# Two-layer transformer decoder with three attention forms and quantised feed-forward

A Trainium2 kernel in raw Bass, and a series of changes to it. Each change is traced through the code, then its result is given.

`attention_part` runs self-attention as 64 steps, 16 heads by 4 batch pairs, with weights and activations split into high and low halves whose products are summed in PSUM. `prepare_part` projects cross-attention keys and values, quantises three weights to NF4 levels and two to ternary, and uses the eight PSUM banks as `pv`. `streams_part` carries four batch elements at a time through the remaining layers in two rounds, stream `s` owning banks `2 * s` and `2 * s + 1`. Each part gives every engine its own program, and explicit semaphores, counted up by the producer and waited on by the consumer, order every shared buffer, including reuse between two vector instructions.

## The inputs

The reference program's inputs, by name, type and shape:

~~~text
x: float32 [8, 256, 256]
ctx_2048: float32 [8, 64, 256]
mask_BxS2_ff1: float32 [8, 64]
mask_BxS2_bk0: bool [8, 64]
L0_attn_w_qkv: float32 [256, 6144]
L0_attn_w_o: float32 [2048, 256]
L0_xattn_Wq: float32 [256, 256]
L0_xattn_bq: float32 [256]
L0_xattn_Wk: float32 [256, 256]
L0_xattn_bk: float32 [256]
L0_xattn_Wv: float32 [256, 256]
L0_xattn_bv: float32 [256]
L0_xattn_Wqf: float32 [64, 16]
L0_xattn_Wkf: float32 [64, 16]
L0_xattn_Wo: float32 [256, 256]
L0_xattn_bo: float32 [256]
L0_ffn_weight1: bfloat16 [704, 256]
L0_ffn_weight2: bfloat16 [704, 256]
L0_ffn_weight3: bfloat16 [256, 704]
L1_xattn_norm_w: float32 [256]
L1_xattn_wq: float32 [256, 256]
L1_xattn_wk: float32 [256, 256]
L1_xattn_wv: float32 [256, 256]
L1_xattn_wo: float32 [256, 256]
L1_xattn_wg: float32 [256, 256]
L1_ffn_c_fc: float32 [256, 1024]
L1_ffn_c_proj: float32 [256, 1024]
~~~

## The kernel

This version passes the check below. Parts that the changes do not touch are left out, as marked.

~~~python
from contextlib import ExitStack
import numpy as np
import concourse.bass as bass
from concourse import mybir
F32 = mybir.dt.float32
F16 = mybir.dt.float16
BF16 = mybir.dt.bfloat16
I32 = mybir.dt.int32
ALU = mybir.AluOpType
ACT = mybir.ActivationFunctionType
AX = mybir.AxisListType
RMAX = bass.bass_isa.ReduceOp.max
RADD = bass.bass_isa.ReduceOp.add
P = 128
B, S, D = 8, 256, 256
KT = D // P
ST = S // P
NT = B * ST
H, DH = 16, 128
M = 64
XH, XD = 16, 16
FD = 64
FF = 704
FFT = (FF + P - 1) // P
RB = 88
FR = FF // RB
F2 = 1024
F2T = F2 // P
SPLIT_TOP = 64.0
ROUND = 12582912.0
LN_EPS = 1e-5
NEG = -1e30
NP = 4
STREAMS = 4
def _bf16(x):
    u = np.asarray(x, np.float32).view(np.uint32).astype(np.uint64)
    return ((u + 0x7FFF + ((u >> 16) & 1)) & 0xFFFF0000).astype(np.uint32).view(np.float32)
def nf4_steps():
# ... lines 39 to 45 left out
def pair_matmuls(nc, out, lhs, rhs, first, last):
    nc.tensor.matmul(out, lhs[0], rhs[0], start=first, stop=False)
    nc.tensor.matmul(out, lhs[0], rhs[1], start=False, stop=False)
    return nc.tensor.matmul(out, lhs[1], rhs[0], start=False, stop=last)
class Shared:
    pass
def attention_part(nc, g, block):
    ctx = ExitStack()
    sb = lambda n, s, d=F32: ctx.enter_context(nc.sbuf_tensor(n, s, d))
    ps = lambda n, s, d=F32: ctx.enter_context(nc.psum_tensor(n, s, d))
    sem = g.sem
    STEPS = H * NP
    TP = NT // NP
    NPAIR = 2 * S
    FIRST, BODY = 3, 2 * NP
    ROUNDS = (STEPS - FIRST) // BODY
# ... lines 62 to 121 left out
    class Step:
        def __init__(self, i, c):
            self.i, self.c = i, c % BODY
            self.u, self.p, self.par = self.c // NP, self.c % NP, self.c % 2
    def run(eng, step):
        for i in range(FIRST):
            step(i, i, i // NP, (i // NP + 1) // 2)
        with eng.Fori(0, ROUNDS) as r:
            base = eng.snap(r * BODY)
            hbase = eng.snap(r * 2)
            for k in range(FIRST, FIRST + BODY):
                step(base + k, k, hbase + k // NP, r + (k // NP + 1) // 2)
        for i in range(FIRST + ROUNDS * BODY, STEPS + 2):
            step(i, i, i // NP, (i // NP + 1) // 2)
    def known(i):
        return isinstance(i, int)
    def runs(i, back):
        return not known(i) or 0 <= i - back < STEPS
    def preps(i, c, k):
        return c % NP == k and (not known(i) or i // NP + 1 < H) and runs(i, 0)
    w_q = g.wqkv_d.rearrange("(k p) (s h e) -> s h p k e", p=P, s=3, e=DH)
    w_vt = g.wqkvt_d.rearrange("(s h e) d -> s h e d", s=3, e=DH)
    w_o = g.w_o_d.rearrange("(h e) d -> h e d", e=DH)
    @block.sync
    def _(sp):
        for b in range(NP):
            sp.dma_start(g.X[:, TP * b:TP * (b + 1), :],
                         g.x_tiles[:, TP * b:TP * (b + 1), :]).then_inc(g.x_loaded[b], 16)
        def load_head(h, u):
            for s in range(2):
                src = w_q[s, h] if known(h) else w_q[s, bass.ds(h, 1)].squeeze(0)
                sp.dma_start(wst[:, u, s, :].rearrange("p (k e) -> p k e", k=KT), src).then_inc(w_loaded[u], 16)
            src = w_vt[2, h] if known(h) else w_vt[2, bass.ds(h, 1)].squeeze(0)
            sp.dma_start(wst[:, u, 2, :], src).then_inc(w_loaded[u], 16)
            src = w_o[h] if known(h) else w_o[bass.ds(h, 1)].squeeze(0)
            sp.dma_start(wst[:, u, 3, :], src).then_inc(w_loaded[u], 16)
        load_head(0, 0)
        load_head(1, 1)
        for dst, src in g.small_loads:
            sp.dma_start(dst, src).then_inc(g.late_loads, 16)
        sp.wait_ge(g.late_loads, 16 * len(g.small_loads))
        with sp.Fori(1, H // 2) as r:
            for u in range(2):
                sp.wait_ge(wlo_ready, r * 2 - 1 + u)
                load_head(r * 2 + u, u)
    @block.gpsimd
    def _(pool):
        pool.wait_ge(g.consts_ready, 1)
        pool.wait_ge(veps_ready, 1)
        nc.gpsimd.tensor_tensor(rstd[:, :], rstd[:, :], g.neg_half[:, 0:NT], ALU.pow).then_inc(rstd_ready, 1)
        pool.wait_ge(amax_ready, 1)
        nc.gpsimd.partition_all_reduce(amall[:, 0, :], amax[:, 0, :], P, RMAX).then_inc(amall_ready, 1)
        pool.wait_ge(amax_ready, 2)
        nc.gpsimd.partition_all_reduce(amall[:, 1, :], amax[:, 1, :], P, RMAX).then_inc(amall_ready, 1)
        with pool.Fori(1, H // 2) as r:
            for u in range(2):
                pool.wait_ge(amax_ready, r * 2 + u + 1)
                pool.sem_inc(pool_turn, 1)
                nc.gpsimd.partition_all_reduce(amall[:, u, :], amax[:, u, :], P, RMAX).then_inc(amall_ready, 1)
    @block.scalar
    def _(act):
        def split_hi(u):
            for s in range(4):
                last = nc.scalar.activation(whi[:, u, s, :], wst[:, u, s, :], ACT.Copy, scale=wsc[:, u, s:s + 1])
            last.then_inc(whi_ready, 1)
        for t in range(NT):
            act.wait_ge(xnt_full, t + 1)
            nc.scalar.activation(xnh[:, :, t * P:(t + 1) * P],
                                 qk_ps[t % 2][:, 0:KT * P].rearrange("p (k n) -> p k n", k=KT),
                                 ACT.Copy).then_inc(xnh_ready, 1)
        act.wait_ge(w_loaded[0], 64)
        act.wait_ge(wscale_ready, 1)
        split_hi(0)
        act.wait_ge(m_full, 1)
        nc.scalar.activation(mhi[:, 0], m_ps[:, :, :], ACT.Copy, scale=1.0 / SPLIT_TOP).then_inc(mhi_ready, 1)
        def step(i, c, h, nth):
            st = Step(i, c)
            if runs(i, 0):
                for s in range(2):
                    act.wait_ge(qk_full, i * 2 + s + 1)
                    nc.scalar.activation(qkh[:, st.par, s, :], qk_ps[s][:, :], ACT.Copy).then_inc(qkhi_ready, 1)
            if runs(i, 1):
                s1 = Step(i, c - 1)
                act.wait_ge(nbias_ready, i)
                for t in range(TP):
                    last = nc.scalar.activation(prob[:, s1.par, t, :], sc_ps[t // ST][:, t % ST, :], ACT.Exp,
                                                bias=nbias[:, t:t + 1], scale=unscale[:, s1.u, 0:1],
                                                accum_out=rowsum[:, s1.par, t:t + 1])
                last.then_inc(exp_ready, 1)
            if preps(i, c, 1):
                act.wait_ge(wscale_ready, h + 2)
                split_hi((st.u + 1) % 2)
            if preps(i, c, 3):
                act.wait_ge(m_full, h + 2)
                nc.scalar.activation(mhi[:, (st.u + 1) % 2], m_ps[:, :, :], ACT.Copy,
                                     scale=1.0 / SPLIT_TOP).then_inc(mhi_ready, 1)
        run(act, step)
    @block.vector
    def _(dve):
# ... lines 221 to 229 left out
        def absmax(u):
            nc.vector.tensor_reduce(amax[:, u, :], wst[:, u], AX.X, ALU.max,
                                    apply_absolute_value=True).then_inc(amax_ready, 1)
        def scales(u, h):
# ... lines 234 to 241 left out
            nc.vector.tensor_scalar(unscale[:, u, 0:1], unscale[:, u, 1:2],
                                    float(DH) ** -0.5 / SPLIT_TOP ** 2, None, ALU.mult).then_inc(unscale_ready, 1)
            nc.vector.tensor_scalar(unscale[:, u, 2:3], unscale[:, u, 2:3], 1.0 / SPLIT_TOP, None,
                                    ALU.mult).then_inc(unscale_ready, 1)
# ... lines 246 to 248 left out
        def split_lo(u):
            for s in range(4):
                last = nc.vector.scalar_tensor_tensor(out=wlo[:, u, s, :], in0=wst[:, u, s, :],
                                                      scalar=wsc[:, u, s:s + 1], in1=whi[:, u, s, :],
                                                      op0=ALU.mult, op1=ALU.subtract)
            last.then_inc(wlo_ready, 1)
        def value_out_lo(u):
            nc.vector.scalar_tensor_tensor(out=mlo[:, u].rearrange("p k d -> p (k d)"),
                                           in0=m_ps[:, :, :].rearrange("p k d -> p (k d)"),
                                           scalar=1.0 / SPLIT_TOP,
                                           in1=mhi[:, u].rearrange("p k d -> p (k d)"),
                                           op0=ALU.mult, op1=ALU.subtract).then_inc(mlo_ready, 1)
# ... lines 261 to 265 left out
        def normalise(t):
            if t >= 2:
                dve.wait_ge(xnt_full, t - 1)
            nc.vector.tensor_scalar(xn[:, t % 2, :], g.X[:, t, :], mv[:, t, 0:1], rstd[:, t:t + 1],
                                    ALU.subtract, ALU.mult).then_inc(xn_ready, 1)
        def xn_lo(t):
            dve.wait_ge(xnh_ready, t + 1)
            nc.vector.tensor_tensor(xnl[:, :, t * P:(t + 1) * P],
                                    qk_ps[t % 2][:, 0:KT * P].rearrange("p (k n) -> p k n", k=KT),
                                    xnh[:, :, t * P:(t + 1) * P], ALU.subtract).then_inc(xnl_ready, 1)
# ... lines 276 to 346 left out
        def value_out(u):
            for k in range(KT):
                last = pair_matmuls(nc, m_ps[:, k, :],
                                    (whi[:, u, 2, k * P:(k + 1) * P], wlo[:, u, 2, k * P:(k + 1) * P]),
                                    (whi[:, u, 3, :], wlo[:, u, 3, :]), True, True)
            last.then_inc(m_full, 1)
# ... lines 353 to 409 left out
def prepare_part(nc, g, block):
    ctx = ExitStack()
    sb = lambda n, s, d=F32: ctx.enter_context(nc.sbuf_tensor(n, s, d))
    sem = g.sem
    levels, starts = nf4_steps()
    BLK = 64
    NBLK = FF * D // BLK
    R3 = FF // BLK
    ctxt = sb("ctx_t", [P, KT, B * M])
    wk0 = sb("wk0_t", [P, KT, D])
    wv0 = sb("wv0_t", [P, KT, D])
    wk1 = sb("wk1_t", [P, KT, D])
    wv1 = sb("wv1_t", [P, KT, D])
    bdk = sb("feature_k", [P, XH // KT, FD])
    bk0 = sb("bk0", [P, KT])
    bv0 = sb("bv0", [P, D])
    keep0 = sb("keep0", [P, NP])
    k0t = sb("k0_t", [P, KT, B * M])
    vaug = sb("v_aug", [P, NP, 2, XH, XD + 1])
    kp = sb("k_prime", [P, NP, KT, XH // KT * FD])
    maski = sb("mask_words", [P, B * M], I32)
    wf = sb("nf4_flat", [RB, 3, FR * D], BF16)
    w3 = sb("nf4_w3", [P, KT, FF], BF16)
    s1 = sb("nf4_s1", [RB, 3, 32], BF16)
    srow = sb("nf4_row_sum", [RB, 3])
    sall = sb("nf4_sum", [RB, 3])
    mean = sb("nf4_mean", [RB, 3], BF16)
    cen = sb("nf4_centered", [RB, 3, 32], BF16)
    cabs = sb("nf4_centered_max", [RB, 3])
    rec3 = sb("nf4_rec3", [RB, 3])
    qf = sb("nf4_qf", [RB, 3], BF16)
    rqf = sb("nf4_rqf", [RB, 3])
    qs = sb("nf4_q", [RB, 3, 32], BF16)
# ... lines 443 to 452 left out
    w3d = sb("nf4_w3_ordered", [P, KT, FR, RB], BF16)
    tf = [sb("c_fc", [P, KT, F2]), sb("c_proj_t", [P, F2T, D])]
    tsum = sb("ternary_sum", [P, 2])
    tall = sb("ternary_all", [P, 2])
    trec = sb("ternary_rec", [P, 2])
    pv = g.PS
    loads = sem("prep_loads")
    loads_n = sem("nf4_loads")
    loads_t = sem("ternary_loads")
    k0_full, k0_ready = sem("k0_full"), sem("k0_ready")
    v0_full, vaug_ready, vaug_clear = sem("v0_full"), sem("vaug_ready"), sem("vaug_clear")
    k1_full, k1_ready = sem("k1_full"), sem("k1_ready")
    v1_full, v1_ready = sem("v1_full"), sem("v1_ready")
    kp_full, kp_ready = sem("kp_full"), sem("kp_ready")
    kv_full, kv_ready = sem("kv_full"), sem("kv_ready")
    mask_ready = sem("mask_ready")
    v1_clear, kv0_clear = sem("v1_clear"), sem("kv0_clear")
    nf = sem("nf4_step")
    nsum_ready, nall_ready = sem("nf4_sum_ready"), sem("nf4_all_ready")
    rep_out, rep_in = sem("nf4_rep_out"), sem("nf4_rep_in")
    nf4_ready = sem("nf4_ready")
    wt_full, wt_ready = sem("wt_full"), sem("wt_ready")
    tsum_ready, tall_ready, tern = sem("tsum_ready"), sem("tall_ready"), sem("ternary_step")
    NF_REP = 14
    @block.sync
    def _(sp):
        view = lambda a: a.rearrange("(k p) n -> p k n", p=P)
        flat = lambda a: a.rearrange("r c -> (r c)").rearrange("(r c) -> r c", r=RB)
        for n, a in enumerate((g.w1_d, g.w2_d, g.w3_d)):
            sp.dma_start(wf[:, n, :], flat(a)).then_inc(loads_n, 16)
        sp.dma_start(w3[:, :, :], view(g.w3_d)).then_inc(loads_n, 16)
        for t, a in ((ctxt, g.ctx_t), (wk0, g.wk0_d), (wv0, g.wv0_d), (wk1, g.wk1_d), (wv1, g.wv1_d)):
            sp.dma_start(t[:, :, :], view(a)).then_inc(loads, 16)
        sp.dma_start(bdk[:, :, :], g.bdk_d.rearrange("p (h f) -> p h f", f=FD)).then_inc(loads, 16)
        sp.dma_start(bk0[:, :], g.bk0_d).then_inc(loads, 16)
        sp.dma_start(bv0[:, :], g.bv0_d.partition_broadcast(P)).then_inc(loads, 16)
        sp.dma_start(keep0[:, :], g.keep0_d).then_inc(loads, 16)
        sp.dma_start(maski[:, :], g.mask1_d.partition_broadcast(P)).then_inc(loads, 16)
        sp.dma_start(tf[0][:, :, :], view(g.c_fc_d)).then_inc(loads_t, 16)
        sp.dma_start(tf[1][:, :, :], view(g.c_proj_d)).then_inc(loads_t, 16)
        sp.wait_ge(nf, NF_REP)
        sp.dma_start(g.scratch[0].rearrange("(r c) -> r c", r=RB), s1[:, 2, :]).then_inc(rep_out, 16)
        sp.dma_start(g.scratch[1].rearrange("(r c) -> r c", r=RB), rep[:, 2, :]).then_inc(rep_out, 16)
        sp.wait_ge(rep_out, 32)
        sp.dma_start(s13[:, :, :], g.scratch[0].rearrange("(k p j) -> p k j", p=P, j=R3)).then_inc(rep_in, 16)
        sp.dma_start(rep3[:, :, :], g.scratch[1].rearrange("(k p j) -> p k j", p=P, j=R3)).then_inc(rep_in, 16)
    @block.gpsimd
    def _(pool):
        pool.wait_ge(nsum_ready, 1)
        nc.gpsimd.partition_all_reduce(sall[:, :], srow[:, :], RB, RADD).then_inc(nall_ready, 1)
        pool.wait_ge(tsum_ready, 2)
        nc.gpsimd.partition_all_reduce(tall[:, :], tsum[:, :], P, RADD).then_inc(tall_ready, 1)
    @block.scalar
    def _(act):
        act.wait_ge(loads, 160)
        for m in range(KT):
            act.wait_ge(k0_full, m + 1)
            nc.scalar.activation(k0t[:, m, :], pv[:, m, :], ACT.Identity, bias=bk0[:, m:m + 1]).then_inc(k0_ready, 1)
        for m in range(KT):
            act.wait_ge(k1_full, m + 1)
            nc.scalar.activation(g.k1t[:, m, :], pv[:, 4 + m, :], ACT.Copy).then_inc(k1_ready, 1)
        for b in range(B):
            act.wait_ge(v1_full, b // 2 * 2 + 2)
            for a in range(2):
                rows = slice(a * M, (a + 1) * M)
                last = nc.scalar.activation(
                    g.v1[rows, b].rearrange("p (j a e) -> p j a e", a=2, e=XD)[:, :, a, :],
                    pv[rows, b // 2, (b % 2) * D:(b % 2 + 1) * D].rearrange("p (j a e) -> p j a e", a=2, e=XD)[:, :, a, :],
                    ACT.Copy)
            last.then_inc(v1_ready, 1)
        for w in range(4):
            act.wait_ge(wt_full, w + 1)
            nc.scalar.activation(g.w12t[:, w // KT, w % KT, :], pv[:, w, :].bitcast(BF16)[:, 0:FF],
                                 ACT.Copy).then_inc(wt_ready, 1)
        act.wait_ge(wt_full, 6)
        for k in range(FFT):
            rows = min(P, FF - k * P)
            last = nc.scalar.activation(g.w3t[0:rows, k, :],
                                        pv[0:rows, 4 + k // 3, :].bitcast(BF16)[:, k % 3 * D:(k % 3 + 1) * D], ACT.Copy)
        last.then_inc(wt_ready, 1)
        act.wait_ge(wt_ready, 5)
        act.wait_ge(v1_ready, B)
        act.wait_ge(k1_ready, KT)
    @block.vector
    def _(dve):
        count = [0]
        def chain(instruction):
            count[0] += 1
            instruction.then_inc(nf, 1)
            return count[0]
        def after_chain():
            dve.wait_ge(nf, count[0])
        nc.vector.memset(vaug[:, :, :, :, :], 0.0).then_inc(vaug_clear, 1)
        nc.vector.memset(g.v1[:, :, :], 0.0).then_inc(v1_clear, 1)
        nc.vector.memset(g.kv0[:, :, :, :], 0.0).then_inc(kv0_clear, 1)
        dve.wait_ge(loads_n, 64)
        chain(nc.vector.tensor_reduce(s1[:, :, :], wf[:, :, :].rearrange("p n (b w) -> p n b w", w=BLK), AX.X, ALU.max,
                                      apply_absolute_value=True))
# ... lines 551 to 563 left out
        chain(nc.vector.tensor_scalar(qf[:, :], rec3[:, :], 128.0, None, ALU.mult))
        after_chain()
        chain(nc.vector.reciprocal(rqf[:, :], qf[:, :]))
        chain(nc.vector.tensor_tensor(qs[:, :, :], cen[:, :, :], qf[:, :].unsqueeze(2).broadcast_to([RB, 3, 32]), ALU.mult))
        after_chain()
        chain(nc.vector.tensor_scalar(qr[:, :, :], qs[:, :, :], ROUND, None, ALU.add))
        after_chain()
        chain(nc.vector.tensor_scalar(qr[:, :, :], qr[:, :, :], -ROUND, -128.0, ALU.add, ALU.max))
        after_chain()
        chain(nc.vector.tensor_scalar(qr[:, :, :], qr[:, :, :], 127.0, None, ALU.min))
        after_chain()
        chain(nc.vector.tensor_tensor(qs[:, :, :], qr[:, :, :], rqf[:, :].unsqueeze(2).broadcast_to([RB, 3, 32]), ALU.mult))
        after_chain()
        chain(nc.vector.tensor_tensor(rep[:, :, :], qs[:, :, :], mean[:, :].unsqueeze(2).broadcast_to([RB, 3, 32]), ALU.add))
        assert count[0] == NF_REP
        after_chain()
        chain(nc.vector.tensor_tensor(sc[0][:, :].rearrange("p (b w) -> p b w", w=BLK),
                                      wf[:, 0:2, :].rearrange("p n (b w) -> p (n b) w", w=BLK),
                                      rs1[:, 0:2, :].rearrange("p n b -> p (n b)").unsqueeze(2).broadcast_to([RB, 64, BLK]),
                                      ALU.mult))
        after_chain()
        chain(nc.vector.tensor_scalar(sc[0][:, :], sc[0][:, :], -1.0, None, ALU.max))
        dve.wait_ge(loads, 160)
        dve.wait_ge(vaug_clear, 1)
        for a in range(2):
            rows = slice(a * M, (a + 1) * M)
            nc.vector.memset(vaug[rows, :, a, :, XD:XD + 1], 1.0).then_inc(vaug_ready, 1)
            for p in range(NP):
                dve.wait_ge(v0_full, NP)
                nc.vector.tensor_tensor(vaug[rows, p, a, :, 0:XD],
                                        pv[rows, 2 + p // 2, p % 2 * D:(p % 2 + 1) * D].rearrange("p (h e) -> p h e", e=XD),
                                        bv0[rows, :].rearrange("p (h e) -> p h e", e=XD), ALU.add).then_inc(vaug_ready, 1)
        for p in range(NP):
            for k in range(KT):
                dve.wait_ge(kp_full, p * KT + k + 1)
                nc.vector.tensor_scalar(kp[:, p, k, :], pv[:, 4 + (p * KT + k) % 4, :], 0.0, keep0[:, p:p + 1],
                                        ALU.max, ALU.mult).then_inc(kp_ready, 1)
        dve.wait_ge(kv0_clear, 1)
        for p in range(NP):
            dve.wait_ge(kv_full, p + 1)
            for a in range(2):
                rows = slice(a * FD, (a + 1) * FD)
                for b in range(2):
                    for q in range(2):
                        last = nc.vector.tensor_copy(
                            g.kv0[rows, 2 * p + b, 4 * q:4 * q + 4, a * (XD + 1):(a + 1) * (XD + 1)],
                            pv[rows, p % 2 * 2 + q, 0:4 * 2 * 34].rearrange("p (j b c) -> p j b c", j=4, b=2)
                            [:, :, b, a * (XD + 1):(a + 1) * (XD + 1)])
            last.then_inc(kv_ready, 1)
        nc.vector.tensor_copy(g.maskf[:, :, :], maski[:, :].rearrange("p (b m) -> p b m", m=M)).then_inc(mask_ready, 1)
        dve.wait_ge(mask_ready, 1)
        nc.vector.tensor_reduce(g.anykey[:, :], g.maskf[:, :, :], AX.X, ALU.max).then_inc(mask_ready, 1)
        dve.wait_ge(mask_ready, 2)
        nc.vector.tensor_scalar(g.maskf[:, :, :], g.maskf[:, :, :], -NEG, NEG, ALU.mult, ALU.add).then_inc(mask_ready, 1)
        dve.wait_ge(loads_t, 32)
        for n in range(2):
            nc.vector.tensor_reduce(tsum[:, n:n + 1], tf[n][:, :, :], AX.XY, ALU.add,
                                    apply_absolute_value=True).then_inc(tsum_ready, 1)
        dve.wait_ge(tall_ready, 1)
        nc.vector.tensor_scalar(g.tscale[:, :], tall[:, :], 1.0 / (D * F2), 1e-5, ALU.mult, ALU.max).then_inc(tern, 1)
        dve.wait_ge(tern, 1)
        nc.vector.reciprocal(trec[:, :], g.tscale[:, :]).then_inc(tern, 1)
        dve.wait_ge(tern, 2)
        nc.vector.tensor_scalar(g.tscale255[:, :], g.tscale[:, 1:2], 1.0 / 255.0, None, ALU.mult).then_inc(tern, 1)
        for n in range(2):
            nc.vector.tensor_scalar(tf[n][:, :, :], tf[n][:, :, :], trec[:, n:n + 1], ROUND, ALU.mult,
                                    ALU.add).then_inc(tern, 1)
        for n in range(2):
            dve.wait_ge(tern, 4 + n)
            nc.vector.tensor_scalar(tf[n][:, :, :], tf[n][:, :, :], -ROUND, -1.0, ALU.add, ALU.max).then_inc(tern, 1)
        for n in range(2):
            dve.wait_ge(tern, 6 + n)
            nc.vector.tensor_scalar((g.t1, g.t2)[n][:, :, :], tf[n][:, :, :], 1.0, None, ALU.min).then_inc(tern, 1)
        dve.wait_ge(rep_in, 32)
        chain(nc.vector.reciprocal(rs13[:, :, :], s13[:, :, :]))
        after_chain()
        chain(nc.vector.tensor_tensor(sc[1][:, :].rearrange("p (b w) -> p b w", w=BLK),
                                      w3[:, :, :].rearrange("p k (b w) -> p (k b) w", w=BLK),
                                      rs13[:, :, :].rearrange("p k j -> p (k j)").unsqueeze(2)
                                      .broadcast_to([P, KT * R3, BLK]), ALU.mult))
        after_chain()
        chain(nc.vector.tensor_scalar(sc[1][:, :], sc[1][:, :], -1.0, None, ALU.max))
        after_chain()
        def nearest_level(x, rows, cols):
            order = [(i, ALU.is_ge, levels[i], pos, ALU.max) for i in range(8, 16)]
            order += [(i, ALU.is_lt, levels[i - 1], neg, ALU.min) for i in range(7, 0, -1)]
            made = []
            for j, (i, compare, level, acc, pick) in enumerate(order):
                first = i in (8, 7)
                into = acc if first else part[j % 2]
                if i == 7:
                    after_chain()
                made.append(chain(nc.vector.tensor_scalar(into[0:rows, 0:cols], x, starts[i - 1], level, compare, ALU.mult)))
                if not first:
                    dve.wait_ge(nf, made[-1])
                    made.append(chain(nc.vector.tensor_tensor(acc[0:rows, 0:cols], acc[0:rows, 0:cols],
                                                              into[0:rows, 0:cols], pick)))
            after_chain()
            chain(nc.vector.tensor_tensor(pos[0:rows, 0:cols], pos[0:rows, 0:cols], neg[0:rows, 0:cols], ALU.add))
            after_chain()
        nearest_level(sc[0][:, :], RB, 2 * FR * D)
        nc.vector.tensor_tensor(sc[0][:, :].rearrange("p (b w) -> p b w", w=BLK),
                                pos[0:RB, :].rearrange("p (b w) -> p b w", w=BLK),
                                rep[:, 0:2, :].rearrange("p n b -> p (n b)").unsqueeze(2).broadcast_to([RB, 64, BLK]),
# ... lines 668 to 675 left out
        for k in range(KT):
            nc.vector.tensor_copy(w3d[:, k, :, :],
                                  sc[1][:, k * FF:(k + 1) * FF].rearrange("p (r c) -> p c r", c=FR)).then_inc(nf4_ready, 1)
        dve.wait_ge(mask_ready, 3)
        dve.wait_ge(tern, 9)
        dve.wait_ge(kv_ready, NP)
    @block.tensor
    def _(pe):
        pe.wait_ge(loads, 160)
        def project(out, w, m, cols, done):
            for k in range(KT):
                last = nc.tensor.matmul(out, w[:, k, m * P:(m + 1) * P], ctxt[:, k, cols], start=k == 0, stop=k == KT - 1)
            last.then_inc(done, 1)
        for m in range(KT):
            project(pv[:, m, :], wk0, m, slice(0, B * M), k0_full)
        for p in range(NP):
            for k in range(KT):
                last = nc.tensor.matmul(pv[:, 2 + p // 2, p % 2 * D:(p % 2 + 1) * D], ctxt[:, k, p * P:(p + 1) * P],
                                        wv0[:, k, :], start=k == 0, stop=k == KT - 1)
            last.then_inc(v0_full, 1)
        for m in range(KT):
            project(pv[:, 4 + m, :], wk1, m, slice(0, B * M), k1_full)
        pe.wait_ge(k0_ready, KT)
        pe.wait_ge(k1_ready, KT)
        for p in range(NP):
            for k in range(KT):
# ... lines 702 to 704 left out
                nc.tensor.matmul(pv[:, 4 + n % 4, :], k0t[:, k, p * P:(p + 1) * P],
                                 bdk[:, :, :].rearrange("p h f -> p (h f)"), start=True, stop=True).then_inc(kp_full, 1)
        pe.wait_ge(vaug_ready, 2 * (NP + 1))
        pe.wait_ge(kp_ready, NP * KT)
        for p in range(NP):
            if p >= 2:
# ... lines 711 to 716 left out
            last.then_inc(kv_full, 1)
        pe.wait_ge(kv_ready, NP)
        pe.wait_ge(v1_clear, 1)
        for b in range(B):
            for a in range(2):
                for k in range(KT):
                    last = nc.tensor.matmul(pv[a * M:(a + 1) * M, b // 2, b % 2 * D:(b % 2 + 1) * D],
                                            ctxt[:, k, b * M:(b + 1) * M], wv1[:, k, :], start=k == 0, stop=k == KT - 1)
            last.then_inc(v1_full, 1)
        pe.wait_ge(v1_ready, B)
        pe.wait_ge(nf4_ready, 1)
# ... lines 728 to 744 left out
def streams_part(nc, g, block):
    ctx = ExitStack()
    R = range(STREAMS)
    sb = lambda n, sh, d=F32: [ctx.enter_context(nc.sbuf_tensor(f"{n}_{s}", sh, d)) for s in R]
    sem = g.sem
    ROUNDS = B // STREAMS
    HK = XH // KT
# ... lines 752 to 764 left out
    PA = [g.PS[:, 2 * s, :] for s in R]
    PB = [g.PS[:, 2 * s + 1, :] for s in R]
# ... lines 767 to 779 left out
    def norm_sems(name):
        return {k: sem(f"{name}_{k}") for k in ("stats", "mv", "veps", "rstd", "xn", "xt_full", "xt_ready", "added")}
# ... lines 782 to 808 left out
    def numbers(eng, it):
        return [eng.snap(it * STREAMS + (s + 1)) for s in R]
    def tile_numbers(eng, it):
        half = FFT // 2
        return [[eng.snap(it * (half * STREAMS) + (q * STREAMS + s + 1)) for s in R] for q in range(half)]
    @block.sync
    def _(sp):
        for s in R:
            sp.sem_inc(out_free[s], 16)
        with sp.Fori(0, ROUNDS) as it:
            n = numbers(sp, it)
            for s in R:
                sp.wait_ge(ter["added"], n[s])
                sp.dma_start(g.out_tiles[:, bass.ds((it * STREAMS + s) * ST, ST), :], xs[s][:, :, :]).then_inc(
                    out_free[s], 16)
        for s in R:
            sp.wait_ge(out_free[s], 16 * (ROUNDS + 1))
    @block.gpsimd
    def _(pool):
        with pool.Fori(0, ROUNDS) as it:
            n = numbers(pool, it)
            for ln in order:
                for s in R:
                    pool.wait_ge(ln["veps"], n[s])
                    nc.gpsimd.tensor_tensor(rstd[s][:, :], rstd[s][:, :], g.neg_half[:, 0:ST], ALU.pow).then_inc(
                        ln["rstd"], 1)
                if ln is lin:
                    for s in R:
                        pool.wait_ge(lin["xn"], n[s])
                        nc.gpsimd.tensor_tensor(xs[s][:, :, :], xs[s][:, :, :], g.bo0[:, :, :], ALU.add).then_inc(
                            bias_added, 1)
    @block.scalar
    def _(act):
        def copy_xt(ln, n):
            for s in R:
                act.wait_ge(ln["xt_full"], n[s])
                nc.scalar.activation(xt[s][:, :, :], tiles(PA[s]), ACT.Copy).then_inc(ln["xt_ready"], 1)
        def copy_ot(full, ready, bank, n):
            for s in R:
                act.wait_ge(full, n[s])
                nc.scalar.activation(ot[s][:, :, :], tiles(bank[s]), ACT.Copy).then_inc(ready, 1)
        def hi_half(ln, done, n):
            for s in R:
                act.wait_ge(ln["xt_full"], n[s])
                nc.scalar.activation(xh[s], tiles(PA[s]), ACT.Copy).then_inc(done, 1)
        with act.Fori(0, ROUNDS) as it:
# ... lines 855 to 885 left out
            for s in R:
                act.wait_ge(mem["xt_full"], n[s])
                for k in range(KT):
                    last = nc.scalar.activation(xt[s][:, k, :], tiles(PA[s])[:, k, :], ACT.Copy,
                                                scale=g.normw[:, k:k + 1])
                last.then_inc(mem["xt_ready"], 1)
            for s in R:
# ... lines 893 to 897 left out
            for t in range(ST):
                for s in R:
                    act.wait_ge(mem_sub[t], n[s])
                    nc.scalar.activation(prob[s], prob[s], ACT.Exp).then_inc(mem_exp[t], 1)
                for s in R:
                    act.wait_ge(mem_pt_full[t], n[s])
                    nc.scalar.activation(pt[s], g.PS[:, 2 * s:2 * s + 2, :].rearrange("p b n -> p (b n)"),
                                         ACT.Copy).then_inc(mem_pt[t], 1)
            copy_ot(mem_ot_full, mem_ot, PB, n)
            hi_half(ter, ter_hi, n)
            for t in range(ST):
                for s in R:
                    act.wait_ge(ter_max[t], n[s])
                    nc.scalar.activation(hid[s], g.PS[:, 2 * s:2 * s + 2, :].rearrange("p b n -> p (b n)"), ACT.Relu,
                                         scale=g.tscale[:, 0:1]).then_inc(ter_relu[t], 1)
                    act.wait_ge(ter_relu[t], n[s])
                    nc.scalar.activation(hid[s], hid[s], ACT.Square).then_inc(ter_sq[t], 1)
                for s in R:
                    act.wait_ge(ter_nt_full[t], n[s])
                    nc.scalar.activation(numt[s], PA[s].bitcast(F16), ACT.Copy).then_inc(ter_nt[t], 1)
    @block.vector
    def _(dve):
        def norm_in(before, ln, n):
            for s in R:
                dve.wait_ge(before, n[s])
# ... lines 923 to 944 left out
        def lo_half(hi, ln, n):
            for s in R:
                dve.wait_ge(hi, n[s])
                nc.vector.tensor_tensor(xl[s], tiles(PA[s]), xh[s], ALU.subtract).then_inc(ln["xt_ready"], 1)
        def add_bank(full, bank, ln, n):
            for s in R:
                dve.wait_ge(full, n[s])
                nc.vector.tensor_tensor(xs[s][:, :, :], xs[s][:, :, :], tiles(bank[s]), ALU.add).then_inc(ln["added"], 1)
        def own(sem_, n, s):
            dve.wait_ge(sem_, n[s])
# ... lines 955 to 1103 left out
    def _(pe):
# ... lines 1105 to 1120 left out
        def features_first(out, w, x):
            for m in range(KT):
                for k in range(KT):
                    last = nc.tensor.matmul(tiles(out)[:, m, :], w[:, k, m * P:(m + 1) * P], x[:, k, :],
                                            start=k == 0, stop=k == KT - 1)
            return last
        def tokens_first(out, x, w):
            for t in range(ST):
                for k in range(KT):
                    last = nc.tensor.matmul(tiles(out)[:, t, :], x[:, k, t * P:(t + 1) * P], w[:, k, :],
                                            start=k == 0, stop=k == KT - 1)
            return last
        with pe.Fori(0, ROUNDS) as it:
# ... lines 1134 to 1136 left out
            for s in R:
                pe.wait_ge(lin["xt_ready"], n[s])
                features_first(PB[s], g.wq0, xt[s]).then_inc(lin_q_full, 1)
            for j in range(4):
                for s in R:
# ... lines 1142 to 1160 left out
            for s in R:
                pe.wait_ge(lin_ot, n[s])
                tokens_first(PB[s], ot[s], g.wo0).then_inc(lin_out, 1)
            turn_xn(ffn, n)
            for m in range(FFT):
# ... lines 1166 to 1206 left out
            for s in R:
                pe.wait_ge(mem["xt_ready"], n[s])
                features_first(PB[s], g.wq1, xt[s]).then_inc(mem_q_full, 1)
            for s in R:
                tokens_first(PA[s], xt[s], g.wg1).then_inc(mem_g_full, 1)
            for t in range(ST):
                for s in R:
# ... lines 1214 to 1237 left out
            for s in R:
                pe.wait_ge(mem_ot, n[s])
                tokens_first(PA[s], ot[s], g.wo1).then_inc(mem_out, 1)
            turn_xn(ter, n)
            for t in range(ST):
                for s in R:
# ... lines 1244 to 1248 left out
                    for hf in range(2):
                        for k in range(KT):
                            for half, x in enumerate((xh[s], xl[s])):
                                last = nc.tensor.matmul((PA, PB)[hf][s], x[:, k, t * P:(t + 1) * P],
                                                        g.t1[:, k, hf * 512:(hf + 1) * 512],
                                                        start=k == 0 and half == 0, stop=k == KT - 1 and half == 1)
                    last.then_inc(ter_h_full[t], 1)
                for s in R:
                    pe.wait_ge(ter_n[t], n[s])
                    for j in range(F2T):
                        last = nc.tensor.transpose(PA[s].bitcast(F16)[:, j * P:(j + 1) * P], num[s][:, j * P:(j + 1) * P],
                                                   g.identh[:, :])
                    last.then_inc(ter_nt_full[t], 1)
                for s in R:
                    pe.wait_ge(ter_nt[t], n[s])
                    for j in range(F2T):
                        last = nc.tensor.matmul(PB[s][:, 0:D], numt[s][:, j * P:(j + 1) * P], g.t2[:, j, :],
                                                start=j == 0, stop=j == F2T - 1)
                    last.then_inc(ter_out[t], 1)
    ctx.close()
def decoder(nc, a, out):
    g = Shared()
    ctx = ExitStack()
    for name, ap in a.items():
        g.__dict__[name] = ap
    sb = lambda n, s, d=F32: ctx.enter_context(nc.sbuf_tensor(n, s, d))
    part_sems = []
    def part_sem(name):
        part_sems.append(nc.alloc_semaphore(name=name))
        return part_sems[-1]
    def end_of_part():
        nc.clear_and_free_semaphores(part_sems)
        part_sems.clear()
        nc.all_engine_barrier()
    g.sem = part_sem
    g.x_tiles = a["x_d"].rearrange("b (t p) d -> p (b t) d", p=P)
    g.out_tiles = out.rearrange("b (t p) d -> p (b t) d", p=P)
    g.scratch = nc.dram_tensor("block_scales", [2, FF * D // 64], BF16, kind="Internal").ap()
# ... lines 1287 to 1290 left out
    g.neg_half = sb("neg_half", [P, NT])
    g.kv0 = sb("kv0", [P, B, XH // 2, 34])
    g.k1t = sb("k1_t", [P, KT, B * M])
    g.v1 = sb("v1", [P, B, D])
    g.maskf = sb("mask_bias", [P, B, M])
    g.anykey = sb("any_key", [P, B])
    g.w12t = sb("w12_t", [P, 2, KT, FF], BF16)
    g.w3t = sb("w3_t", [P, FFT, D])
    g.t1 = sb("ternary1", [P, KT, F2], F16)
    g.t2 = sb("ternary2_t", [P, F2T, D], F16)
    g.tscale = sb("ternary_scale", [P, 2])
    g.tscale255 = sb("ternary_scale_255", [P, 1])
    g.small_loads = []
    for name, shape in (("wq0", [P, KT, D]), ("wo0", [P, KT, D]), ("wq1", [P, KT, D]), ("wo1", [P, KT, D]),
                        ("wg1", [P, KT, D])):
        t = sb(name, shape)
        g.small_loads.append((t[:, :, :], a[name + "_d"].rearrange("(k p) n -> p k n", p=P)))
        g.__dict__[name] = t
    for name, shape, src in (("bdq", [P, 512], a["bdq_d"]), ("bq0", [P, KT], a["bq0_d"]), ("normw", [P, KT], a["normw_d"]),
                             ("headmask", [P, XH // KT], a["headmask_d"])):
        t = sb(name, shape)
        g.small_loads.append((t[:, :], src))
        g.__dict__[name] = t
    g.bo0 = sb("bo0", [P, ST, D])
    for t in range(ST):
        g.small_loads.append((g.bo0[:, t, :], a["bo0_d"].partition_broadcast(P)))
    g.x_loaded = [g.sem(f"x_loaded{p}") for p in range(NP)]
    g.consts_ready = g.sem("consts_ready")
    g.ident_clear = g.sem("ident_clear")
    g.ident_ready = g.sem("ident_ready")
    g.late_loads = g.sem("late_loads")
    with nc.Block() as block:
        @block.gpsimd
        def _(pool):
            nc.gpsimd.memset(g.neg_half[:, :], -0.5).then_inc(g.consts_ready, 1)
            for n, m in enumerate((g.ident, g.identb, g.identh)):
                nc.gpsimd.memset(m[:, :], 0.0).then_inc(g.ident_clear, 1)
                pool.wait_ge(g.ident_clear, n + 1)
                nc.gpsimd.affine_select(out=m[:, :], in_=m[:, :], compare_op=ALU.not_equal, fill=1.0, base=0,
                                        pattern=[[-1, P]], channel_multiplier=1).then_inc(g.ident_ready, 1)
# ... lines 1331 to 1333 left out
    g.PS = ctx.enter_context(nc.psum_tensor("banks", [P, 8, 512], F32))
# ... lines 1335 to 1340 left out
def kernel(**inputs):
    import concourse.bacc as bacc
    from concourse.bass_utils import run_bass_kernel_spmd
    x = {k: np.asarray(v) for k, v in inputs.items()}
    def block_diagonal(w):
        out = np.zeros((XH // KT, XD, XH // KT, FD), w.dtype)
        for h in range(XH // KT):
            out[h, :, h, :] = w
        return out.reshape(P, -1)
    columns = lambda v: v.reshape(KT, P).T
    head_of_row = np.arange(P)[:, None] // XD == np.arange(XH // KT)[None, :]
    host = {
        "x_d": x["x"],
        "ctx_t": x["ctx_2048"].reshape(B * M, D).T,
        "wqkv_d": x["L0_attn_w_qkv"],
        "wqkvt_d": x["L0_attn_w_qkv"].T,
        "w_o_d": x["L0_attn_w_o"],
        "wq0_d": x["L0_xattn_Wq"].T, "wk0_d": x["L0_xattn_Wk"].T, "wv0_d": x["L0_xattn_Wv"].T,
        "wo0_d": x["L0_xattn_Wo"].T,
        "bq0_d": columns(x["L0_xattn_bq"]), "bk0_d": columns(x["L0_xattn_bk"]),
        "bv0_d": x["L0_xattn_bv"], "bo0_d": x["L0_xattn_bo"],
        "bdq_d": block_diagonal(x["L0_xattn_Wqf"].T), "bdk_d": block_diagonal(x["L0_xattn_Wkf"].T),
        "keep0_d": x["mask_BxS2_ff1"].reshape(NP, P).T,
        "mask1_d": np.pad(x["mask_BxS2_bk0"].reshape(-1, 1).view(np.uint8), ((0, 0), (0, 3))).view(np.int32)[:, 0],
        "w1_d": x["L0_ffn_weight1"], "w2_d": x["L0_ffn_weight2"], "w3_d": x["L0_ffn_weight3"],
        "normw_d": columns(x["L1_xattn_norm_w"]),
        "wq1_d": x["L1_xattn_wq"].T, "wk1_d": x["L1_xattn_wk"].T, "wv1_d": x["L1_xattn_wv"].T,
        "wo1_d": x["L1_xattn_wo"].T, "wg1_d": x["L1_xattn_wg"].T,
        "c_fc_d": x["L1_ffn_c_fc"], "c_proj_d": x["L1_ffn_c_proj"].T,
        "headmask_d": head_of_row.astype(np.float32),
    }
    nc = bacc.Bacc("TRN2", target_bir_lowering=False, num_devices=1)
    arrays, aps = {}, {}
    for name, value in host.items():
        value = np.ascontiguousarray(value)
        arrays["in_" + name] = value
        aps[name] = nc.dram_tensor("in_" + name, value.shape, mybir.dt.from_np(value.dtype), kind="ExternalInput").ap()
    out = nc.dram_tensor("out_0", (B, S, D), F32, kind="ExternalOutput").ap()
    decoder(nc, aps, out)
    result = run_bass_kernel_spmd(nc, [arrays], core_ids=[0])
    return result.results[0]["out_0"]
~~~

## The check

Each version is built for the chip and then run in the instruction-level simulator with its race detector on. The run must end, and the outputs must be finite and agree with the reference within bounds. A version can fail by a data race (a PSUM bank conflict among them), a semaphore race, a deadlock, NaN or inf, wrong values, a read of memory that it has not written, or a refusal by the build. The simulator fills memory that was never written with NaN and refuses most reads of bytes that still belong to an earlier tile.

## Change 1, to the kernel above

This one passes the check and is taken as given; a later change starts from it.

~~~diff
--- before.py
+++ after.py
@@ -139,9 +139,9 @@
         return not known(i) or 0 <= i - back < STEPS
     def preps(i, c, k):
         return c % NP == k and (not known(i) or i // NP + 1 < H) and runs(i, 0)
-    w_q = g.wqkv_d.rearrange("(k p) (s h e) -> s h p k e", p=P, s=3, e=DH)
-    w_vt = g.wqkvt_d.rearrange("(s h e) d -> s h e d", s=3, e=DH)
-    w_o = g.w_o_d.rearrange("(h e) d -> h e d", e=DH)
+    w_q = g.dram["wqkv_d"].rearrange("(k p) (s h e) -> s h p k e", p=P, s=3, e=DH)
+    w_vt = g.dram["wqkvt_d"].rearrange("(s h e) d -> s h e d", s=3, e=DH)
+    w_o = g.dram["w_o_d"].rearrange("(h e) d -> h e d", e=DH)
     @block.sync
     def _(sp):
         for b in range(NP):
@@ -478,18 +478,18 @@
     def _(sp):
         view = lambda a: a.rearrange("(k p) n -> p k n", p=P)
         flat = lambda a: a.rearrange("r c -> (r c)").rearrange("(r c) -> r c", r=RB)
-        for n, a in enumerate((g.w1_d, g.w2_d, g.w3_d)):
+        for n, a in enumerate((g.dram["w1_d"], g.dram["w2_d"], g.dram["w3_d"])):
             sp.dma_start(wf[:, n, :], flat(a)).then_inc(loads_n, 16)
-        sp.dma_start(w3[:, :, :], view(g.w3_d)).then_inc(loads_n, 16)
-        for t, a in ((ctxt, g.ctx_t), (wk0, g.wk0_d), (wv0, g.wv0_d), (wk1, g.wk1_d), (wv1, g.wv1_d)):
+        sp.dma_start(w3[:, :, :], view(g.dram["w3_d"])).then_inc(loads_n, 16)
+        for t, a in ((ctxt, g.dram["ctx_t"]), (wk0, g.dram["wk0_d"]), (wv0, g.dram["wv0_d"]), (wk1, g.dram["wk1_d"]), (wv1, g.dram["wv1_d"])):
             sp.dma_start(t[:, :, :], view(a)).then_inc(loads, 16)
-        sp.dma_start(bdk[:, :, :], g.bdk_d.rearrange("p (h f) -> p h f", f=FD)).then_inc(loads, 16)
-        sp.dma_start(bk0[:, :], g.bk0_d).then_inc(loads, 16)
-        sp.dma_start(bv0[:, :], g.bv0_d.partition_broadcast(P)).then_inc(loads, 16)
-        sp.dma_start(keep0[:, :], g.keep0_d).then_inc(loads, 16)
-        sp.dma_start(maski[:, :], g.mask1_d.partition_broadcast(P)).then_inc(loads, 16)
-        sp.dma_start(tf[0][:, :, :], view(g.c_fc_d)).then_inc(loads_t, 16)
-        sp.dma_start(tf[1][:, :, :], view(g.c_proj_d)).then_inc(loads_t, 16)
+        sp.dma_start(bdk[:, :, :], g.dram["bdk_d"].rearrange("p (h f) -> p h f", f=FD)).then_inc(loads, 16)
+        sp.dma_start(bk0[:, :], g.dram["bk0_d"]).then_inc(loads, 16)
+        sp.dma_start(bv0[:, :], g.dram["bv0_d"].partition_broadcast(P)).then_inc(loads, 16)
+        sp.dma_start(keep0[:, :], g.dram["keep0_d"]).then_inc(loads, 16)
+        sp.dma_start(maski[:, :], g.dram["mask1_d"].partition_broadcast(P)).then_inc(loads, 16)
+        sp.dma_start(tf[0][:, :, :], view(g.dram["c_fc_d"])).then_inc(loads_t, 16)
+        sp.dma_start(tf[1][:, :, :], view(g.dram["c_proj_d"])).then_inc(loads_t, 16)
         sp.wait_ge(nf, NF_REP)
         sp.dma_start(g.scratch[0].rearrange("(r c) -> r c", r=RB), s1[:, 2, :]).then_inc(rep_out, 16)
         sp.dma_start(g.scratch[1].rearrange("(r c) -> r c", r=RB), rep[:, 2, :]).then_inc(rep_out, 16)
@@ -1269,8 +1269,7 @@
 def decoder(nc, a, out):
     g = Shared()
     ctx = ExitStack()
-    for name, ap in a.items():
-        g.__dict__[name] = ap
+    g.dram = a
     sb = lambda n, s, d=F32: ctx.enter_context(nc.sbuf_tensor(n, s, d))
     part_sems = []
     def part_sem(name):
~~~

## Change 2, on top of change 1

~~~diff
--- before.py
+++ after.py
@@ -1300,16 +1300,17 @@
     g.tscale = sb("ternary_scale", [P, 2])
     g.tscale255 = sb("ternary_scale_255", [P, 1])
     g.small_loads = []
-    for name, shape in (("wq0", [P, KT, D]), ("wo0", [P, KT, D]), ("wq1", [P, KT, D]), ("wo1", [P, KT, D]),
-                        ("wg1", [P, KT, D])):
-        t = sb(name, shape)
+    def weight(name):
+        t = sb(name, [P, KT, D])
         g.small_loads.append((t[:, :, :], a[name + "_d"].rearrange("(k p) n -> p k n", p=P)))
-        g.__dict__[name] = t
-    for name, shape, src in (("bdq", [P, 512], a["bdq_d"]), ("bq0", [P, KT], a["bq0_d"]), ("normw", [P, KT], a["normw_d"]),
-                             ("headmask", [P, XH // KT], a["headmask_d"])):
-        t = sb(name, shape)
-        g.small_loads.append((t[:, :], src))
-        g.__dict__[name] = t
+        return t
+    def table(name, cols):
+        t = sb(name, [P, cols])
+        g.small_loads.append((t[:, :], a[name + "_d"]))
+        return t
+    g.wq0, g.wo0, g.wq1, g.wo1, g.wg1 = (weight(n) for n in ("wq0", "wo0", "wq1", "wo1", "wg1"))
+    g.bdq, g.bq0, g.normw = table("bdq", 512), table("bq0", KT), table("normw", KT)
+    g.headmask = table("headmask", XH // KT)
     g.bo0 = sb("bo0", [P, ST, D])
     for t in range(ST):
         g.small_loads.append((g.bo0[:, t, :], a["bo0_d"].partition_broadcast(P)))
~~~

The change replaces the two loops that allocate and register the small weights and tables with helpers `weight` and `table`, whose results are assigned to named attributes of `g`. Two things are to be checked: whether each attribute receives the tensor of its own name with its former shape, and whether `g.small_loads` still holds every load once, so that the `late_loads` wait covers them all.

`weight` allocates `[P, KT, D]`, the shape that all five entries of the removed weight list carried, and returns the tensor it has just named. The generator runs over `("wq0", "wo0", "wq1", "wo1", "wg1")`, and the targets on the left stand in that order. `table("bdq", 512)`, `table("bq0", KT)`, `table("normw", KT)` and `table("headmask", XH // KT)` give `[P, 512]`, `[P, 2]`, `[P, 2]` and `[P, 8]`, the old shapes, and `a[name + "_d"]` spells the four old sources. Each attribute holds the tensor of its own name, which is what `g.__dict__[name] = t` stored.

Each helper call appends one pair. Unpacking exhausts the generator, so five weights are appended, then four tables, then the `bo0` loop adds ST = 2. That makes eleven entries in the former order. The sync block of `attention_part` issues one DMA of 16 per entry and waits for `16 * len(g.small_loads)` = 176, a count that needs all eleven loads.

Verdict: it passes the check.

Result: the version passed the check.

## Change 3, to the kernel above

~~~diff
--- before.py
+++ after.py
@@ -5,7 +5,7 @@
 F32 = mybir.dt.float32
 F16 = mybir.dt.float16
 BF16 = mybir.dt.bfloat16
-I32 = mybir.dt.int32
+U8 = mybir.dt.uint8
 ALU = mybir.AluOpType
 ACT = mybir.ActivationFunctionType
 AX = mybir.AxisListType
@@ -427,7 +427,7 @@
     k0t = sb("k0_t", [P, KT, B * M])
     vaug = sb("v_aug", [P, NP, 2, XH, XD + 1])
     kp = sb("k_prime", [P, NP, KT, XH // KT * FD])
-    maski = sb("mask_words", [P, B * M], I32)
+    mask8 = sb("mask8", [P, B * M], U8)
     wf = sb("nf4_flat", [RB, 3, FR * D], BF16)
     w3 = sb("nf4_w3", [P, KT, FF], BF16)
     s1 = sb("nf4_s1", [RB, 3, 32], BF16)
@@ -487,7 +487,7 @@
         sp.dma_start(bk0[:, :], g.bk0_d).then_inc(loads, 16)
         sp.dma_start(bv0[:, :], g.bv0_d.partition_broadcast(P)).then_inc(loads, 16)
         sp.dma_start(keep0[:, :], g.keep0_d).then_inc(loads, 16)
-        sp.dma_start(maski[:, :], g.mask1_d.partition_broadcast(P)).then_inc(loads, 16)
+        sp.dma_start(mask8[:, :], g.mask1_d.partition_broadcast(P)).then_inc(loads, 16)
         sp.dma_start(tf[0][:, :, :], view(g.c_fc_d)).then_inc(loads_t, 16)
         sp.dma_start(tf[1][:, :, :], view(g.c_proj_d)).then_inc(loads_t, 16)
         sp.wait_ge(nf, NF_REP)
@@ -512,7 +512,7 @@
             act.wait_ge(k1_full, m + 1)
             nc.scalar.activation(g.k1t[:, m, :], pv[:, 4 + m, :], ACT.Copy).then_inc(k1_ready, 1)
         for b in range(B):
-            act.wait_ge(v1_full, b // 2 * 2 + 2)
+            act.wait_ge(v1_full, b + 1)
             for a in range(2):
                 rows = slice(a * M, (a + 1) * M)
                 last = nc.scalar.activation(
@@ -589,7 +589,7 @@
             rows = slice(a * M, (a + 1) * M)
             nc.vector.memset(vaug[rows, :, a, :, XD:XD + 1], 1.0).then_inc(vaug_ready, 1)
             for p in range(NP):
-                dve.wait_ge(v0_full, NP)
+                dve.wait_ge(v0_full, p + 1)
                 nc.vector.tensor_tensor(vaug[rows, p, a, :, 0:XD],
                                         pv[rows, 2 + p // 2, p % 2 * D:(p % 2 + 1) * D].rearrange("p (h e) -> p h e", e=XD),
                                         bv0[rows, :].rearrange("p (h e) -> p h e", e=XD), ALU.add).then_inc(vaug_ready, 1)
@@ -610,7 +610,7 @@
                             pv[rows, p % 2 * 2 + q, 0:4 * 2 * 34].rearrange("p (j b c) -> p j b c", j=4, b=2)
                             [:, :, b, a * (XD + 1):(a + 1) * (XD + 1)])
             last.then_inc(kv_ready, 1)
-        nc.vector.tensor_copy(g.maskf[:, :, :], maski[:, :].rearrange("p (b m) -> p b m", m=M)).then_inc(mask_ready, 1)
+        nc.vector.tensor_copy(g.maskf[:, :, :], mask8[:, :].rearrange("p (b m) -> p b m", m=M)).then_inc(mask_ready, 1)
         dve.wait_ge(mask_ready, 1)
         nc.vector.tensor_reduce(g.anykey[:, :], g.maskf[:, :, :], AX.X, ALU.max).then_inc(mask_ready, 1)
         dve.wait_ge(mask_ready, 2)
@@ -651,8 +651,6 @@
             for j, (i, compare, level, acc, pick) in enumerate(order):
                 first = i in (8, 7)
                 into = acc if first else part[j % 2]
-                if i == 7:
-                    after_chain()
                 made.append(chain(nc.vector.tensor_scalar(into[0:rows, 0:cols], x, starts[i - 1], level, compare, ALU.mult)))
                 if not first:
                     dve.wait_ge(nf, made[-1])
@@ -907,7 +905,7 @@
             hi_half(ter, ter_hi, n)
             for t in range(ST):
                 for s in R:
-                    act.wait_ge(ter_max[t], n[s])
+                    act.wait_ge(ter_h_full[t], n[s])
                     nc.scalar.activation(hid[s], g.PS[:, 2 * s:2 * s + 2, :].rearrange("p b n -> p (b n)"), ACT.Relu,
                                          scale=g.tscale[:, 0:1]).then_inc(ter_relu[t], 1)
                     act.wait_ge(ter_relu[t], n[s])
@@ -1361,7 +1359,7 @@
         "bv0_d": x["L0_xattn_bv"], "bo0_d": x["L0_xattn_bo"],
         "bdq_d": block_diagonal(x["L0_xattn_Wqf"].T), "bdk_d": block_diagonal(x["L0_xattn_Wkf"].T),
         "keep0_d": x["mask_BxS2_ff1"].reshape(NP, P).T,
-        "mask1_d": np.pad(x["mask_BxS2_bk0"].reshape(-1, 1).view(np.uint8), ((0, 0), (0, 3))).view(np.int32)[:, 0],
+        "mask1_d": x["mask_BxS2_bk0"].reshape(-1).view(np.uint8),
         "w1_d": x["L0_ffn_weight1"], "w2_d": x["L0_ffn_weight2"], "w3_d": x["L0_ffn_weight3"],
         "normw_d": columns(x["L1_xattn_norm_w"]),
         "wq1_d": x["L1_xattn_wq"].T, "wk1_d": x["L1_xattn_wk"].T, "wv1_d": x["L1_xattn_wv"].T,
~~~

The change loads the mask as bytes into `mask8`, lowers the `v1_full` and `v0_full` waits, drops an `after_chain()` in `nearest_level`, and gates the Relu on `ter_h_full`. Two things are to be checked: whether matmul writes to each `pv` bank stay apart from reads released by `v1_full` and `v0_full`, and whether each read of `part[1]` finishes before its next write.

`pv` is `g.PS`, eight banks of 512 fp32. The tensor engine writes value block `p` to `pv[:, 2 + p // 2, p % 2 * D:(p % 2 + 1) * D]`, so blocks 0 and 1 share bank 2, and it adds one to `v0_full` per block with no wait between blocks. The first vector add, `a` = 0 and `p` = 0, now passes at `v0_full` 1 and reads partitions 0 to 63 of bank 2. That count covers block 0 alone; nothing holds back block 1's matmuls into the same bank. The Trainium skill's PSUM page states that two engines on one bank and quadrant collide even on disjoint columns, so the read races block 1.

`act.wait_ge(v1_full, b + 1)` has the same fault in bank 0, but those matmuls stand behind `pe.wait_ge(vaug_ready, 2 * (NP + 1))`, which needs every add, so bank 2 is met first.

`i == 15` and `i == 6` both use `part[1]`, and without `after_chain()` no wait covers the `max` update between them. That code follows the adds in the vector program.

Verdict: it fails with a data race.

Result: the version failed with a data race.

~~~text
PsumBankConflict: PSUM bank conflict (core 0): DVE READ(banks) and the earlier PE WRITE(banks) both use PSUM bank 2, partitions 0-31, and nothing orders them: the earlier instruction is PE instruction #3720 and engine DVE is only synchronized with PE instructions through #3718. Two engines may not access one 2048-byte PSUM bank within the same 32-partition quadrant at the same time, reads included and whether or not their bytes overlap (here partitions 0-127 on PE and 0-63 on DVE): the bank is one single-ported RAM per partition and the hardware does not arbitrate. On trn2 the NEFF runs to completion and NRT reports TRAINIUM_NC_ERROR_TYPE_PSUM_COLLISION (NRT_EXEC_COMPLETED_WITH_ERR, code 1004), a colliding read can return corrupted data and a colliding Activation or DVE write is mostly dropped; measured for every pairing of a PE write, an Activation read or write and a DVE read or write in one block, clean across quadrants and across banks. Order the two with a semaphore wait, or put them on different banks. (neuron-cc's scheduler fences such pairs, in a pass concourse does not run; Tile serializes the accesses to each PSUM bank.)
[cut]
~~~

## Change 4, to the kernel above

~~~diff
--- before.py
+++ after.py
@@ -651,8 +651,6 @@
             for j, (i, compare, level, acc, pick) in enumerate(order):
                 first = i in (8, 7)
                 into = acc if first else part[j % 2]
-                if i == 7:
-                    after_chain()
                 made.append(chain(nc.vector.tensor_scalar(into[0:rows, 0:cols], x, starts[i - 1], level, compare, ALU.mult)))
                 if not first:
                     dve.wait_ge(nf, made[-1])
~~~

The change removes the `after_chain()` that `nearest_level` ran before the comparison for `i == 7`, where the order moves from the `pos` levels to the `neg` levels. Two things are to be checked: whether the `pos` update that reads `part[1]` for `i == 15` is complete before `i == 6` rewrites `part[1]`, and whether every earlier read of `neg` is complete before `i == 7` writes it.

`order` puts `i` = 8 to 15 at `j` = 0 to 7 and `i` = 7 to 1 at `j` = 8 to 14. With `part[j % 2]`, `i == 15` and `i == 6` both use `part[1]`. The first call starts with `count[0]` at 19: 14 at `NF_REP`, two for `sc[0]`, three for `sc[1]`. The `i == 15` comparison is link 33, `dve.wait_ge(nf, made[-1])` waits for 33, and the `max` update that reads `part[1]` is link 34. The `i == 7` comparison, link 35, is a `first` and brings no wait. Link 36, for `i == 6`, then writes `part[1]` with only 33 links known complete, and races the read of link 34. The Trainium skill's VectorE page measured a stale read directly after a write, which one intervening vector operation removes; here a write follows a read and link 35 intervenes, so the detector's ordering rule is broken rather than a hazard measured on the chip.

`neg` is read by the `min` updates and by the closing addition of `pos` and `neg`. An `after_chain()` follows that addition, so `neg` is free before any later `i == 7`.

Verdict: it fails with a data race.

Result: the version failed with a data race.

~~~text
RaceCondition: Single-core race (core 0)
WRITE(nf4_part1) without proper synchronization with prior op READ(nf4_part1) which is DVE instruction #1079, but this WRITE is only synchronized with DVE instructions through #1078.
Prior Instruction I-2634 : DVE TensorTensor wait:S[nf4_step]>=33 out=[dt.bfloat16@nf4_pos_set:[[4096, 88], [1, 4096]]] in=[dt.bfloat16@nf4_pos_set:[[4096, 88], [1, 4096]], dt.bfloat16@nf4_part1_set:[[4096, 88], [1, 4096]]] op=AluOpType.max  update:S[nf4_step]++1
[cut]
~~~

## Change 5, to the kernel above

~~~diff
--- before.py
+++ after.py
@@ -512,7 +512,7 @@
             act.wait_ge(k1_full, m + 1)
             nc.scalar.activation(g.k1t[:, m, :], pv[:, 4 + m, :], ACT.Copy).then_inc(k1_ready, 1)
         for b in range(B):
-            act.wait_ge(v1_full, b // 2 * 2 + 2)
+            act.wait_ge(v1_full, b + 1)
             for a in range(2):
                 rows = slice(a * M, (a + 1) * M)
                 last = nc.scalar.activation(
~~~

The change lets the scalar engine copy batch `b` of `g.v1` out of `pv` once `v1_full` reaches `b + 1`, instead of waiting for both batches of a pair. Two things are to be checked: whether the copy of an even batch is kept apart from the matmuls writing the next batch into `pv` bank `b // 2`, and whether `v1_full` at `b + 1` covers both row halves of batch `b`.

Batch `b` is written to `pv[a * M:(a + 1) * M, b // 2, b % 2 * D:(b % 2 + 1) * D]`, so batches 0 and 1 take columns 0 to 255 and 256 to 511 of bank 0. The tensor engine's loop over `b` contains no wait: after batch 0 has raised `v1_full`, batch 1's matmuls follow into partitions 0 to 63 of bank 0. The scalar engine, at `b` = 0 and `a` = 0, now passes at `v1_full` 1 and reads partitions 0 to 63 of that bank. A count of 1 says nothing about batch 1. The Trainium skill's PSUM page states that two engines on one bank and quadrant collide, disjoint columns included, and that the hardware does not arbitrate. The copy races batch 1, and batches 2, 4 and 6 stand the same way.

The increment hangs on `last`, the `a` = 1, `k` = 1 matmul of the batch. That page also states that matmuls complete in program order, so `b + 1` covers both row halves. The values are complete, but their bank may still be written to when they are read.

Verdict: it fails with a data race.

Result: the version failed with a data race.

~~~text
PsumBankConflict: PSUM bank conflict (core 0): Activation READ(banks) and the earlier PE WRITE(banks) both use PSUM bank 0, partitions 0-31, and nothing orders them: the earlier instruction is PE instruction #3774 and engine Activation is only synchronized with PE instructions through #3772. Two engines may not access one 2048-byte PSUM bank within the same 32-partition quadrant at the same time, reads included and whether or not their bytes overlap (here partitions 0-63 on PE and 0-63 on Activation): the bank is one single-ported RAM per partition and the hardware does not arbitrate. On trn2 the NEFF runs to completion and NRT reports TRAINIUM_NC_ERROR_TYPE_PSUM_COLLISION (NRT_EXEC_COMPLETED_WITH_ERR, code 1004), a colliding read can return corrupted data and a colliding Activation or DVE write is mostly dropped; measured for every pairing of a PE write, an Activation read or write and a DVE read or write in one block, clean across quadrants and across banks. Order the two with a semaphore wait, or put them on different banks. (neuron-cc's scheduler fences such pairs, in a pass concourse does not run; Tile serializes the accesses to each PSUM bank.)
[cut]
~~~
